# A change to a kernel

A Trainium2 kernel in Tile. Each change is traced through the code before it is run; then its result is given, and at the end why.

## The reference

~~~python
import numpy as np
import jax
import jax.numpy as jnp
def _softmax(x, axis=-1):
    return jax.nn.softmax(x, axis=axis)
def _gelu(x):
    return jax.nn.gelu(x, approximate=True)
def _silu(x):
    return jax.nn.silu(x)
def _sigmoid(x):
    return jax.nn.sigmoid(x)
def _layernorm(x, axis=-1, eps=1e-05):
    m = jnp.mean(x, axis=axis, keepdims=True)
    v = jnp.var(x, axis=axis, keepdims=True)
    return (x - m) / jnp.sqrt(v + eps)
def _scatter_add(tgt, idx, src, axis=0):
    return tgt.at[idx].add(src)
def _segment_sum(src, seg, n):
    return jax.ops.segment_sum(src, seg, n)
kernel_name = 'mk_cond_resid_d1_seqx_r2_4806c4'
def setup_inputs(seed: int=0):
    np.random.seed(seed)
    _w = jnp.asarray
    def _rec_inputs():
        import jax
        import jax.numpy as jnp
        _rk = jax.random.key(seed)
        x = 0.000341 + 1 * jax.random.normal(jax.random.fold_in(_rk, 1), (4, 1024, 512), jnp.float32)
        _lenS = 1024 - jax.random.randint(jax.random.fold_in(_rk, 7), (4,), 0, max(1, 1024 // 4) + 1, jnp.int32)
        _lenS2 = 1024 - jax.random.randint(jax.random.fold_in(_rk, 8), (4,), 0, max(1, 1024 // 4) + 1, jnp.int32)
        cond_512 = -0.003599 + 1.01223 * jax.random.normal(jax.random.fold_in(_rk, 11), (4, 256), jnp.float32)
        return (x, cond_512)
    x, cond_512 = _rec_inputs()
    def _L0_cond_setup():
        import jax, jax.numpy as jnp
        import numpy as np
        B, L, D = (8, 1024, 512)
        key = jax.random.key(seed)
        k0, k1, k2, k3 = jax.random.split(key, 4)
        hidden0 = jax.random.normal(k0, (B, D // 2), dtype=jnp.float32)
        hidden1 = jax.random.normal(k1, (B, D // 2), dtype=jnp.float32)
        x = jax.random.normal(k2, (B, L, D), dtype=jnp.float32)
        W = jax.random.normal(k3, (3 * D, D), dtype=jnp.float32) * (1.0 / np.sqrt(3 * D))
        b = jnp.zeros((D,), dtype=jnp.float32)
        return {'hidden0': hidden0, 'hidden1': hidden1, 'x': x, 'W': W, 'b': b}
    _L0_cond_all = _L0_cond_setup()
    _L0_cond_in = {k: v for k, v in _L0_cond_all.items() if k in ('W', 'b')}
    del _L0_cond_all
    return {'x': x, 'cond_512': cond_512, 'L0_cond_W': _L0_cond_in['W'], 'L0_cond_b': _L0_cond_in['b']}
def reference(x, cond_512, L0_cond_W, L0_cond_b):
    import jax
    import jax.numpy as jnp
    def _L0_cond_ref(hidden0, hidden1, x, W, b):
        import jax, jax.numpy as jnp
        import numpy as np
        B, L, D = (8, 1024, 512)
        hidden = jnp.concatenate([hidden0, hidden1], axis=-1)
        x_mean = jnp.mean(x, axis=1, keepdims=True)
        ones_L = jnp.ones((1, L, 1), dtype=x.dtype)
        fused = jnp.concatenate([x, x_mean * ones_L, hidden[:, None, :] * ones_L], axis=-1)
        relation = jax.nn.relu(jnp.einsum('bld,do->blo', fused, W) + b)
        return relation
    x = x + _L0_cond_ref(cond_512, cond_512, x, L0_cond_W, L0_cond_b)
    return x
_drawn_inputs = setup_inputs
def setup_inputs(seed=0):
    import zlib
    import numpy as np
    out = dict(_drawn_inputs(seed))
    spreads = {'L0_cond_b': (0.0, 0.1)}
    factors = {}
    for name, (base, spread) in spreads.items():
        noise = np.random.default_rng([zlib.crc32(name.encode()), seed]).standard_normal(out[name].shape)
        drawn = base * np.exp(spread * noise) if base else spread * noise
        out[name] = jnp.asarray(drawn.astype(out[name].dtype))
    for name, factor in factors.items():
        out[name] = (out[name] * factor).astype(out[name].dtype)
    return out
~~~

## The kernel

This version passes the check below.

~~~python
from contextlib import ExitStack
import concourse.bass as bass
import concourse.tile as tile
from concourse import mybir
from concourse.masks import make_identity
from concourse._compat import with_exitstack
F32 = mybir.dt.float32
F32R = mybir.dt.float32r
BF16 = mybir.dt.bfloat16
AF = mybir.ActivationFunctionType
ALU = mybir.AluOpType
AX = mybir.AxisListType
PSUM = bass.MemoryType.PSUM
N_WARM = 11
@with_exitstack
def kernel_body(
    ctx: ExitStack,
    tc: tile.TileContext,
    x: bass.AP,
    cond: bass.AP,
    W: bass.AP,
    b: bass.AP,
    out: bass.AP,
):
    nc = tc.nc
    B, L, D = x.shape
    H = cond.shape[1]
    P = 128
    Q = 32
    NQ = P // Q
    J = D // P
    KH = H // P
    T = 512
    NB = T // Q
    GR = L // T
    NG = B * GR
    HT = T // 2
    HB = NB // 2
    NZ = 6
    LEAD = 11
    const = ctx.enter_context(tc.tile_pool(name="const", bufs=1))
    zpool = ctx.enter_context(tc.tile_pool(name="zpool", bufs=NZ))
    spool = ctx.enter_context(tc.tile_pool(name="spool", bufs=J + LEAD))
    small = ctx.enter_context(tc.tile_pool(name="small", bufs=2))
    rpool = ctx.enter_context(tc.tile_pool(name="rpool", bufs=4))
    opool = ctx.enter_context(tc.tile_pool(name="opool", bufs=2))
    ps_o = ctx.enter_context(tc.tile_pool(name="ps_o", bufs=6, space=PSUM))
    ps_x = ctx.enter_context(tc.tile_pool(name="ps_x", bufs=2, space=PSUM))
    ctx.enter_context(tc.manual_schedule())
    xv = x.rearrange("r (g n t) (i d) -> (r g) i t n d", t=Q, n=NB, i=NQ)
    ov = out.rearrange("r (g n t) (i d) -> (r g) i t n d", t=Q, n=NB, i=NQ)
    Wv = W.rearrange("(s i j a) o -> s i a j o", i=NQ, j=J, a=Q)
    def quarter(i):
        return slice(i * Q, (i + 1) * Q)
    ident = const.tile([P, P], F32, name="ident")
    make_identity(nc, ident)
    zs = {}
    def load_x(g, n0=0, n1=NB, engines=(nc.sync,) * 4):
        if g not in zs:
            zs[g] = zpool.tile([P, NB, P], F32, tag="z", name=f"z{g}")
        for i in range(NQ):
            engines[i].dma_start(out=zs[g][quarter(i), n0:n1], in_=xv[g, i, :, n0:n1])
    def load_w(w, s, j0=0, j1=J, engines=(nc.sync,) * 4):
        for i in range(NQ):
            engines[i].dma_start(out=w[quarter(i), j0:j1], in_=Wv[s, i, :, j0:j1])
    both = (nc.sync, nc.sync, nc.scalar, nc.scalar)
    w_x = const.tile([P, J, D], F32, name="w_x")
    w_mean = const.tile([P, J, D], F32, name="w_mean")
    load_x(0, 0, HB, both)
    load_w(w_x, 0, 0, J // 2, both)
    load_w(w_x, 0, J // 2, J)
    c_sb = const.tile([B, H], F32, name="c_sb")
    nc.gpsimd.dma_start(out=c_sb, in_=cond)
    bT = const.tile([P, J], F32, name="bT")
    for i in range(NQ):
        nc.gpsimd.dma_start(
            out=bT[quarter(i)], in_=b.rearrange("(i j a) -> i a j", i=NQ, j=J)[i]
        )
    load_x(0, HB, NB)
    load_x(1)
    load_w(w_mean, 1)
    w_cond = const.tile([P, 2, KH * D], F32, name="w_cond")
    nc.sync.dma_start(
        out=w_cond.rearrange("p s (h o) -> p s h o", h=KH),
        in_=W[2 * D : 3 * D].rearrange("(s h p) o -> p s h o", p=P, h=KH),
    )
    for g in range(2, NZ):
        load_x(g)
    warm = const.tile([P, T], BF16, name="warm")
    nc.vector.memset(warm, 0.0)
    ones = const.tile([P, 1], F32, name="ones")
    nc.vector.memset(ones, 1.0)
    table_warm = const.tile([P, 1], F32, name="table_warm")
    nc.scalar.activation(table_warm, ones, AF.Relu)
    pw = ps_x.tile([P, T], F32, tag="aux", name="pw")
    pt = pw[:, : KH * B].rearrange("p (h b) -> p h b", h=KH)
    cT = const.tile([P, KH, B], F32, name="cT")
    def warm_up(n):
        for _ in range(n):
            nc.tensor.matmul(
                pw[:, KH * B :], lhsT=warm[:, :P], rhs=warm[:, KH * B :], start=True, stop=True
            )
    warm_up(N_WARM - 4)
    for h in range(KH):
        nc.tensor.matmul(
            pt[:, h, :], lhsT=c_sb[:, h * P : (h + 1) * P], rhs=ident[:B, :B],
            start=True, stop=True,
        )
    warm_up(4)
    quarters = const.tile([P, NQ, Q], F32, name="quarters")
    w_hi = const.tile([P, J, D], F32R, name="w_hi")
    w_lo = const.tile([P, J, D], F32R, name="w_lo")
    def given(t):
        return t.rearrange("p (i c a) -> p c i a", i=NQ, c=J)
    def reordered(t):
        return t.rearrange("p (c i a) -> p c i a", c=J, i=NQ)
    def split_w_hi(eng, j):
        out_, in_ = reordered(w_hi[:, j, :]), given(w_x[:, j, :])
        if eng is nc.scalar:
            eng.activation(out_, in_, AF.Copy)
        else:
            eng.tensor_copy(out_, in_)
    def split_w_lo(eng, j):
        eng.tensor_tensor(
            reordered(w_lo[:, j, :]),
            given(w_x[:, j, :]),
            reordered(w_hi[:, j, :].bitcast(F32)),
            ALU.subtract,
        )
    xT, hi, lo = {}, {}, {}
    NS = GR + 1
    sums = const.tile([P, B, J, NS], F32, name="sums")
    nc.gpsimd.memset(sums, 0.0)
    def prep_tiles(g):
        hi[g], lo[g] = [], []
    def turn(g, j, t0=0, t1=T):
        if not t0:
            if g > 1:
                xT[g, j] = ps_x.tile([P, T], F32, tag="aux", name=f"xT{g}_{j}")
            elif not j:
                first = opool.tile([P, J, T], F32, tag="o", name=f"xT{g}")
                for k in range(J):
                    xT[g, k] = first[:, k, :]
            hi[g].append(spool.tile([P, T], F32R, tag="hi", name=f"hi{g}_{j}"))
            lo[g].append(spool.tile([P, T], F32R, tag="lo", name=f"lo{g}_{j}"))
        nc.vector.transpose(
            xT[g, j][:, t0:t1].rearrange("p (n t) -> p n t", t=Q),
            zs[g][:, t0 // Q : t1 // Q, j * Q : (j + 1) * Q],
        )
    def split_hi(g, j, t0=0, t1=T):
        r, s = divmod(g, GR)
        if t0:
            s = NS - 1
        nc.scalar.activation(
            hi[g][j][:, t0:t1], xT[g, j][:, t0:t1], AF.Copy,
            accum_out=sums[:, r, j, s : s + 1],
        )
    def split_lo(g, j, t0=0, t1=T):
        nc.vector.tensor_tensor(
            lo[g][j][:, t0:t1], xT[g, j][:, t0:t1], hi[g][j][:, t0:t1].bitcast(F32),
            ALU.subtract,
        )
    wc = const.tile([P, KH * D], F32, name="wc")
    parts, totals = {}, {}
    def cond_weights(eng):
        eng.tensor_tensor(wc, w_cond[:, 0, :], w_cond[:, 1, :], ALU.add)
    def weigh_cond(r):
        terms = parts[r]
        for k in range(KH):
            nc.scalar.activation(
                terms[:, J + k, :], wc[:, k * D : (k + 1) * D], AF.Copy,
                scale=cT[:, k, r : r + 1],
            )
    def total(r):
        tot = small.tile([P, J], F32, tag="tot", name=f"tot{r}")
        nc.vector.tensor_reduce(tot, sums[:, r], AX.X, ALU.add)
        nc.vector.tensor_scalar(tot, tot, 1.0 / L, None, ALU.mult)
        totals[r] = tot
    def weigh_mean(r):
        parts[r] = small.tile([P, J + KH, D], F32, tag="terms", bufs=1, name=f"terms{r}")
        for j in range(J):
            nc.scalar.activation(
                parts[r][:, j, :], w_mean[:, j, :], AF.Copy, scale=totals[r][:, j : j + 1]
            )
    def add_up(r, eng):
        t = parts[r]
        eng.tensor_tensor(t[:, 0:2, :], t[:, 0:2, :], t[:, 2:4, :], ALU.add)
        eng.tensor_tensor(t[:, 0, :], t[:, 0, :], t[:, 1, :], ALU.add)
        for k in range(KH):
            eng.tensor_tensor(t[:, 0, :], t[:, 0, :], t[:, J + k, :], ALU.add)
    def add_partitions(r):
        terms = parts[r]
        turned = terms[:, 1, :]
        nc.vector.transpose(turned, terms[:, 0, :])
        s = small.tile([P, D // Q], F32, tag="s", name=f"s{r}")
        nc.vector.tensor_reduce(s, turned.rearrange("p (k a) -> p k a", a=Q), AX.X, ALU.add)
        parts[r] = s
    biases = {}
    def bias_term(r):
        pb = ps_x.tile([P, NQ, J], F32, tag="aux", name=f"pb{r}")
        nc.tensor.matmul(
            pb.rearrange("p i c -> p (i c)"), lhsT=quarters.rearrange("p i a -> p (i a)"),
            rhs=parts.pop(r), start=True, stop=True,
        )
        t = small.tile([P, J], F32, tag="bias", name=f"bias{r}")
        for i in range(NQ):
            q = quarter(i)
            nc.vector.tensor_tensor(t[q], pb[q, i, :], bT[q], ALU.add)
        biases[r] = t
    def bank(g, c):
        return ps_o.tile([P, T], F32, tag="po", name=f"po{g}_{c}")
    def passes(g):
        return ((w_hi, hi[g]), (w_lo, hi[g]), (w_hi, lo[g]))
    def product(po, g, c, t0=0, t1=T):
        n = 0
        for w, v in passes(g):
            for j in range(J):
                nc.tensor.matmul(
                    po[:, t0:t1], lhsT=w[:, j, c * P : (c + 1) * P], rhs=v[j][:, t0:t1],
                    start=(n == 0), stop=(n == 3 * J - 1),
                )
                n += 1
    def product_in_order(pos, order, t0, t1):
        for n, (w, v, j) in enumerate(order):
            for c in range(J):
                nc.tensor.matmul(
                    pos[c][:, t0:t1], lhsT=w[:, j, c * P : (c + 1) * P], rhs=v[j][:, t0:t1],
                    start=(n == 0), stop=(n == len(order) - 1),
                )
    outs, ys = {}, {}
    def keep(g, c, po):
        y = rpool.tile([P, T], F32, tag="kept", name=f"kept{g}_{c}")
        nc.scalar.activation(y, po, AF.Copy)
        return y
    def relu(g, c, po, t0=0, t1=T):
        y = rpool.tile([P, T], F32, tag="y", name=f"y{g}_{c}_{t0}")
        nc.scalar.activation(
            y[:, t0:t1], po[:, t0:t1], AF.Relu, bias=biases[g // GR][:, c : c + 1]
        )
        ys[g, c, t0] = y
    def turn_back(g, c, t0=0, t1=T):
        if g not in outs:
            outs[g] = opool.tile([P, NB, P], F32, tag="o", name=f"o{g}")
        nc.vector.transpose(
            outs[g][:, t0 // Q : t1 // Q, c * Q : (c + 1) * Q],
            ys.pop((g, c, t0))[:, t0:t1].rearrange("p (n t) -> p n t", t=Q),
        )
    def add_x(eng, g, n0, n1, c=None):
        d = slice(0, P) if c is None else slice(c * Q, (c + 1) * Q)
        o = outs[g][:, n0:n1, d]
        eng.tensor_tensor(o, o, zs[g][:, n0:n1, d], ALU.add)
    def store(g, n0=0, n1=NB, engines=(nc.sync,) * 4):
        for i in range(NQ):
            engines[i].dma_start(out=ov[g, i, :, n0:n1], in_=outs[g][quarter(i), n0:n1])
    prep_tiles(0)
    prep_tiles(1)
    for j in range(J):
        turn(0, j, 0, HT)
        split_hi(0, j, 0, HT)
    split_w_hi(nc.vector, 0)
    split_w_hi(nc.scalar, 1)
    split_lo(0, 0, 0, HT)
    split_lo(0, 1, 0, HT)
    split_w_hi(nc.vector, 3)
    split_w_hi(nc.scalar, 2)
    split_lo(0, 2, 0, HT)
    split_lo(0, 3, 0, HT)
    for j in range(J):
        split_w_lo(nc.vector if j < J // 2 else nc.gpsimd, j)
    for j in range(J):
        turn(0, j, HT, T)
        split_hi(0, j, HT, T)
    for j in range(J):
        split_lo(0, j, HT, T)
    nc.vector.tensor_copy(cT, pt)
    pos = [bank(0, c) for c in range(J)]
    product_in_order(
        pos,
        [(w_hi, hi[0], 0), (w_hi, hi[0], 1), (w_hi, lo[0], 0), (w_hi, lo[0], 1)]
        + [(w_hi, hi[0], 3), (w_hi, hi[0], 2), (w_hi, lo[0], 3), (w_hi, lo[0], 2)]
        + [(w_lo, hi[0], j) for j in range(J)],
        0, HT,
    )
    for j in range(J):
        turn(1, j)
        split_hi(1, j)
    split_lo(1, 0)
    total(0)
    for j in range(1, J):
        split_lo(1, j)
    delta = small.tile([P, Q], F32, tag="delta", bufs=1, name="delta")
    nc.vector.tensor_reduce(
        delta, ident.rearrange("p (i a) -> p a i", i=NQ), AX.X, ALU.add
    )
    nc.vector.tensor_copy(quarters, delta.unsqueeze(1).to_broadcast([P, NQ, Q]))
    product_in_order(pos, [(w, v, j) for w, v in passes(0) for j in range(J)], HT, T)
    cond_weights(nc.vector)
    weigh_mean(0)
    kept = [keep(0, c, pos[c]) for c in range(J)]
    weigh_cond(0)
    add_up(0, nc.gpsimd)
    waiting = [(0, c, kept[c]) for c in range(J)]
    in_sbuf = {(0, c) for c in range(J)}
    ready, turned = [], []
    todo = [(g, j) for g in range(2, NG) for j in range(J)]
    at = {2 * J - 1: [lambda: add_partitions(0), lambda: bias_term(0)]}
    def split_turned(step):
        while turned:
            g, j = turned.pop(0)
            split_lo(g, j)
            if g % GR == GR - 1:
                r = g // GR
                if j == J - 1:
                    total(r)
                    weigh_mean(r)
                    weigh_cond(r)
                    add_up(r, nc.gpsimd)
                    at[step + 5] = [lambda: add_partitions(r), lambda: bias_term(r)]
    def turn_back_ready():
        while ready:
            g, c = ready.pop(0)
            turn_back(g, c)
            if c == J - 1:
                add_x(nc.gpsimd, g, 0, HB)
                add_x(nc.gpsimd, g, HB, NB)
                store(g)
                if g + NZ < NG:
                    load_x(g + NZ)
    for g in range(1, NG - 1):
        for c in range(J):
            step = g * J + c
            po = bank(g, c)
            product(po, g, c)
            fresh = []
            while waiting and waiting[0][0] // GR in biases and len(fresh) < 2:
                g1, c1, po1 = waiting.pop(0)
                relu(g1, c1, po1)
                fresh.append((g1, c1))
            new = 0
            while todo and new < 2 and todo[0][0] * J + todo[0][1] <= step + LEAD:
                g1, c1 = todo.pop(0)
                if c1 == 0:
                    prep_tiles(g1)
                turn(g1, c1)
                split_hi(g1, c1)
                split_turned(step)
                turned.append((g1, c1))
                new += 1
            if not new:
                split_turned(step)
            if step in at:
                split_turned(step)
            for f in at.pop(step, []):
                f()
            turn_back_ready()
            ready += fresh
            held = [n for n, (g1, c1, po1) in enumerate(waiting) if not (g1, c1) in in_sbuf]
            if len(held) > 4:
                g1, c1, po1 = waiting[held[0]]
                waiting[held[0]] = (g1, c1, keep(g1, c1, po1))
                in_sbuf.add((g1, c1))
            waiting.append((g, c, po))
    g = NG - 1
    for t0 in (0, HT):
        n0, n1 = t0 // Q, (t0 + HT) // Q
        for c in range(J):
            po = bank(g, c)
            product(po, g, c, t0, t0 + HT)
            turn_back_ready()
            for f in at.pop(g * J + c, []) if not t0 else []:
                f()
            while waiting:
                g1, c1, po1 = waiting.pop(0)
                relu(g1, c1, po1)
                turn_back_ready()
                ready.append((g1, c1))
            turn_back_ready()
            relu(g, c, po, t0, t0 + HT)
            turn_back(g, c, t0, t0 + HT)
            add_x(nc.vector if t0 and c == J - 1 else nc.gpsimd, g, n0, n1, c)
        store(g, n0, n1, (nc.sync, nc.sync, nc.sync, nc.gpsimd) if t0 else (nc.sync,) * 4)
_INS = ["x", "cond_512", "L0_cond_W", "L0_cond_b"]
_OUTS = [((4, 1024, 512), "float32")]
def kernel(**inputs):
    import numpy as _np
    import concourse.bacc as _bacc
    import concourse.tile as _tile
    from concourse import mybir as _mybir
    from concourse.bass_utils import run_bass_kernel_spmd as _run
    nc = _bacc.Bacc("TRN2", target_bir_lowering=False, num_devices=1)
    arrays, args = {}, []
    for name in _INS:
        a = _np.ascontiguousarray(inputs[name])
        arrays[f"in_{name}_dram"] = a
        args.append(nc.dram_tensor(f"in_{name}_dram", a.shape, _mybir.dt.from_np(a.dtype), kind="ExternalInput").ap())
    for i, (shape, dtype) in enumerate(_OUTS):
        dt = _mybir.dt.from_np(_np.dtype(dtype))
        args.append(nc.dram_tensor(f"out_{i}_dram", shape, dt, kind="ExternalOutput").ap())
    with _tile.TileContext(nc) as tc:
        kernel_body(tc, *args)
    r = _run(nc, [arrays], core_ids=[0])
    return r.results[0]["out_0_dram"]
~~~

## The check

Each version is built for the chip and then run in the instruction-level simulator with its race detector on. The run must end, and the outputs must be finite and agree with the reference within bounds. A version can fail by a data race, a semaphore race, a deadlock, NaN or inf, wrong values, a read of memory that it has not written, or a refusal by the build. The simulator fills memory that was never written with NaN and refuses most reads of bytes that still belong to an earlier tile. Tile gives a tile its slot at its first write; tiles of one tag take their slots in the order in which the code first writes them, while other ready work may be reordered; a deadlock over slots is found when the kernel is built.

## Change 1, to the kernel above

~~~diff
--- before.py
+++ after.py
@@ -39,11 +39,12 @@
     NZ = 6
     LEAD = 11
     const = ctx.enter_context(tc.tile_pool(name="const", bufs=1))
+    wpool = ctx.enter_context(tc.tile_pool(name="wpool", bufs=1))
     zpool = ctx.enter_context(tc.tile_pool(name="zpool", bufs=NZ))
-    spool = ctx.enter_context(tc.tile_pool(name="spool", bufs=J + LEAD))
+    spool = ctx.enter_context(tc.tile_pool(name="spool", bufs=J + LEAD + 2))
     small = ctx.enter_context(tc.tile_pool(name="small", bufs=2))
     rpool = ctx.enter_context(tc.tile_pool(name="rpool", bufs=4))
-    opool = ctx.enter_context(tc.tile_pool(name="opool", bufs=2))
+    opool = ctx.enter_context(tc.tile_pool(name="opool", bufs=3))
     ps_o = ctx.enter_context(tc.tile_pool(name="ps_o", bufs=6, space=PSUM))
     ps_x = ctx.enter_context(tc.tile_pool(name="ps_x", bufs=2, space=PSUM))
     ctx.enter_context(tc.manual_schedule())
@@ -64,7 +65,7 @@
         for i in range(NQ):
             engines[i].dma_start(out=w[quarter(i), j0:j1], in_=Wv[s, i, :, j0:j1])
     both = (nc.sync, nc.sync, nc.scalar, nc.scalar)
-    w_x = const.tile([P, J, D], F32, name="w_x")
+    w_x = wpool.tile([P, J, D], F32, tag="w", name="w_x")
     w_mean = const.tile([P, J, D], F32, name="w_mean")
     load_x(0, 0, HB, both)
     load_w(w_x, 0, 0, J // 2, both)
@@ -79,13 +80,6 @@
     load_x(0, HB, NB)
     load_x(1)
     load_w(w_mean, 1)
-    w_cond = const.tile([P, 2, KH * D], F32, name="w_cond")
-    nc.sync.dma_start(
-        out=w_cond.rearrange("p s (h o) -> p s h o", h=KH),
-        in_=W[2 * D : 3 * D].rearrange("(s h p) o -> p s h o", p=P, h=KH),
-    )
-    for g in range(2, NZ):
-        load_x(g)
     warm = const.tile([P, T], BF16, name="warm")
     nc.vector.memset(warm, 0.0)
     ones = const.tile([P, 1], F32, name="ones")
@@ -165,7 +159,8 @@
     def cond_weights(eng):
         eng.tensor_tensor(wc, w_cond[:, 0, :], w_cond[:, 1, :], ALU.add)
     def weigh_cond(r):
-        terms = parts[r]
+        terms = small.tile([P, J + KH, D], F32, tag="terms", bufs=1, name=f"terms{r}")
+        parts[r] = terms
         for k in range(KH):
             nc.scalar.activation(
                 terms[:, J + k, :], wc[:, k * D : (k + 1) * D], AF.Copy,
@@ -176,9 +171,8 @@
         nc.vector.tensor_reduce(tot, sums[:, r], AX.X, ALU.add)
         nc.vector.tensor_scalar(tot, tot, 1.0 / L, None, ALU.mult)
         totals[r] = tot
-    def weigh_mean(r):
-        parts[r] = small.tile([P, J + KH, D], F32, tag="terms", bufs=1, name=f"terms{r}")
-        for j in range(J):
+    def weigh_mean(r, j0=0, j1=J):
+        for j in range(j0, j1):
             nc.scalar.activation(
                 parts[r][:, j, :], w_mean[:, j, :], AF.Copy, scale=totals[r][:, j : j + 1]
             )
@@ -228,10 +222,6 @@
                     start=(n == 0), stop=(n == len(order) - 1),
                 )
     outs, ys = {}, {}
-    def keep(g, c, po):
-        y = rpool.tile([P, T], F32, tag="kept", name=f"kept{g}_{c}")
-        nc.scalar.activation(y, po, AF.Copy)
-        return y
     def relu(g, c, po, t0=0, t1=T):
         y = rpool.tile([P, T], F32, tag="y", name=f"y{g}_{c}_{t0}")
         nc.scalar.activation(
@@ -267,6 +257,13 @@
     split_lo(0, 3, 0, HT)
     for j in range(J):
         split_w_lo(nc.vector if j < J // 2 else nc.gpsimd, j)
+    w_cond = wpool.tile([P, 2, KH * D], F32, tag="w", name="w_cond")
+    nc.sync.dma_start(
+        out=w_cond.rearrange("p s (h o) -> p s h o", h=KH),
+        in_=W[2 * D : 3 * D].rearrange("(s h p) o -> p s h o", p=P, h=KH),
+    )
+    for g in range(2, NZ):
+        load_x(g)
     for j in range(J):
         turn(0, j, HT, T)
         split_hi(0, j, HT, T)
@@ -295,12 +292,13 @@
     nc.vector.tensor_copy(quarters, delta.unsqueeze(1).to_broadcast([P, NQ, Q]))
     product_in_order(pos, [(w, v, j) for w, v in passes(0) for j in range(J)], HT, T)
     cond_weights(nc.vector)
+    kept = opool.tile([P, J, T], F32, tag="o", name="kept")
+    for c in range(J):
+        nc.scalar.activation(kept[:, c, :], pos[c], AF.Copy)
+    weigh_cond(0)
     weigh_mean(0)
-    kept = [keep(0, c, pos[c]) for c in range(J)]
-    weigh_cond(0)
     add_up(0, nc.gpsimd)
-    waiting = [(0, c, kept[c]) for c in range(J)]
-    in_sbuf = {(0, c) for c in range(J)}
+    waiting = [(0, c, kept[:, c, :]) for c in range(J)]
     ready, turned = [], []
     todo = [(g, j) for g in range(2, NG) for j in range(J)]
     at = {2 * J - 1: [lambda: add_partitions(0), lambda: bias_term(0)]}
@@ -310,18 +308,21 @@
             split_lo(g, j)
             if g % GR == GR - 1:
                 r = g // GR
-                if j == J - 1:
+                if j == 1:
+                    weigh_cond(r)
+                elif j == J - 1:
                     total(r)
-                    weigh_mean(r)
-                    weigh_cond(r)
-                    add_up(r, nc.gpsimd)
+                    weigh_mean(r, 0, J // 2)
+                    at[step + 1] = [
+                        lambda: weigh_mean(r, J // 2, J), lambda: add_up(r, nc.gpsimd)
+                    ]
                     at[step + 5] = [lambda: add_partitions(r), lambda: bias_term(r)]
     def turn_back_ready():
         while ready:
             g, c = ready.pop(0)
             turn_back(g, c)
             if c == J - 1:
-                add_x(nc.gpsimd, g, 0, HB)
+                add_x(nc.gpsimd if g % GR else nc.vector, g, 0, HB)
                 add_x(nc.gpsimd, g, HB, NB)
                 store(g)
                 if g + NZ < NG:
@@ -354,11 +355,6 @@
                 f()
             turn_back_ready()
             ready += fresh
-            held = [n for n, (g1, c1, po1) in enumerate(waiting) if not (g1, c1) in in_sbuf]
-            if len(held) > 4:
-                g1, c1, po1 = waiting[held[0]]
-                waiting[held[0]] = (g1, c1, keep(g1, c1, po1))
-                in_sbuf.add((g1, c1))
             waiting.append((g, c, po))
     g = NG - 1
     for t0 in (0, HT):
~~~

### Trace

1. Hunks in diff order.
- Pools: `wpool` is added (one buffer, tag `w`). `spool` goes from 15 to 17 buffers per tag, `opool` from 2 to 3.
- `w_x` moves to `wpool` tag `w`. The `w_cond` load and `load_x(2..5)` move from before the warm-up to after the `split_w_lo` calls, and `w_cond` takes tag `w`.
- `weigh_cond` now creates the `terms` tile (tag `terms`, `bufs=1`). `weigh_mean` takes a j range and no longer creates it.
- `keep` goes, with tag `kept`. The prologue `kept` becomes one `opool` tile, tag `o`, shape [128,4,512].
- `split_turned` calls `weigh_cond(r)` at j == 1, half of `weigh_mean` at j == 3, and puts the other half and `add_up` in `at[step + 1]`.
- One `add_x` moves to vector for even g. The `held` block goes, so PSUM tag `po` is no longer relieved early.

2. Space, per partition. `spool` adds 2 tags × 2 × 2 KiB = 8 KiB and `opool` adds 8 KiB. Tag `kept` frees 4 × 2 KiB = 8 KiB, and sharing `w_x` with `w_cond` frees 8 KiB (4·512·4 bytes equals 2·1024·4 bytes). The net is 0.

3. Does `w_cond` land on `w_x` while `w_x` is still read? The readers of `w_x` are `split_w_hi` and `split_w_lo`, all emitted before the new DMA. The slot passes at the release of `w_x`, so the sync DMA waits for them. Those readers need only earlier loads. `load_x(2..5)` queue behind the DMA, and the first reader of group 2 is `turn(2,0)` at step 4. The name `w_cond` is bound before `cond_weights(nc.vector)` runs. This closes.

4. Tag `o` with three slots: xT0, xT1, `kept`, then o0 in slot 0. xT0's last reader is the second-half `split_lo(0, j)`, well before `turn_back(0,0)` at step 9. o1 takes xT1's slot, o2 takes `kept`'s slot; the `kept` slices are read by `relu` at steps 8 and 9. This closes.

5. Does removing `held` starve `po`? Banks are 6. Prologue `pos` take 0–3 and are released by the copies into `kept`; 1_0 and 1_1 take 4 and 5, 1_2 to 2_1 take 0–3 by step 9. At step 10, 2_2 needs the bank of 1_0, whose `relu(1, 0, ...)` is emitted after `product` in the same step. That `relu` needs `biases[0]`, whose matmul is at step 7, and a `y` slot freed by `turn_back(0,0)` at step 9. Neither needs the step 10 product. The tensor queue waits for ScalarE without a cycle. At step 13 the sixth bank is 3_1, and 2_0 and 2_1 are released there. PSUM closes.

6. Loop schedule for `todo`: limit is step + 11. Step 4 turns (2,0),(2,1); step 5 (2,2),(2,3); step 6 (3,0),(3,1); step 7 (3,2),(3,3). Steps 8 and 9 turn group 4, step 10 turns (5,0),(5,1), then one tile per step: (5,2) at 11, (5,3) at 12.

7. Can `terms1` get its single slot when `weigh_cond(1)` first writes it? At step 7, after `turn(3,2)` and `split_hi(3,2)`, `split_turned` pops (3,1): `split_lo(3,1)`, then `if j == 1: weigh_cond(r)`. `terms0` still has a later user: `add_partitions(0)`, in `at[7]`, run at the end of step 7. So ScalarE's `weigh_cond(1)` must wait for VectorE's `add_partitions(0)`.

8. What must VectorE do before `add_partitions(0)`? Emission in step 7 goes on: `turn(3,3)`, `split_hi(3,3)`, `split_lo(3,2)`. Then `if step in at: split_turned(step)` pops (3,3): `split_lo(3,3)`, `total(1)`, `weigh_mean(1, 0, 2)`. Only then come `add_partitions(0)` and `bias_term(0)`.
- ScalarE order: `split_hi(3,2)`, `weigh_cond(1)`, `split_hi(3,3)`.
- VectorE order: `turn(3,3)`, `split_lo(3,2)`, `split_lo(3,3)`, `total(1)`, `add_partitions(0)`.
`split_lo(3,3)` reads `hi[3][3]`, which `split_hi(3,3)` writes, and `total(1)` reads its `accum_out`. So `split_hi(3,3)` sits behind `weigh_cond(1)`, which waits for `add_partitions(0)`, which sits behind `split_lo(3,3)`, which waits for `split_hi(3,3)`. The Trainium skill states that the ScalarE and VectorE queues are strict FIFO, so in emitted order this is a cycle.

9. The earlier code also wrote `terms1` before `add_partitions(0)`: `weigh_mean(1)` followed the pop of (3,3). There ScalarE had already issued `split_hi(3,3)`, and `total(1)` on VectorE did not need `weigh_mean(1)`, so the wait ended. Moving the first write up to j == 1 puts a needed `split_hi` behind it. That is the difference.

10. Could reordering undo it? If the build may move the ready `split_hi(3,3)` ahead of the blocked `weigh_cond(1)`, the cycle opens, since data alone does not close it. The kernel enters `tc.manual_schedule()`, whose name points to emitted order per engine; its lines are not printed.

11. The next trip: (5,1) is popped at step 11, so `weigh_cond(2)` precedes `add_partitions(1)` in `at[12]`. At step 12 the forced `split_turned` pops (5,3), and `split_lo(5,3)` needs `split_hi(5,3)` behind `weigh_cond(2)`. The same cycle stands. For r = 3, (7,1) is popped at step 19, after `add_partitions(2)` at step 17, which is free.

12. Remaining places. The lambdas in `at[step + 1]` take `r` from their own call's frame, and no later pop in that call changes it. `at[8]`, `at[13]`, `at[22]` do not collide with `at[12]`, `at[17]`, `at[26]`. `parts[r]` exists before `weigh_mean` in every trip, the prologue included. `add_x` on vector has SBUF operands only.

13. Weighing. Space, PSUM and the `w` and `o` tags close. The single `terms` slot, claimed at j == 1, forms a wait cycle between ScalarE and VectorE at step 7 in emitted order, and it is met first. The forecast is a deadlock, most likely found by the build; the doubt is whether ready work may pass the blocked write.

Verdict before the run: it deadlocks (chance of passing: 27 in 100).

### Result

The version deadlocked.

~~~text
DeadlockException: Deadlock detected!
Tile terms1_452 (needed by I-453, InstActivation from kernel.py::165) is waiting for a slot of tag 'terms' of pool 'small' (bufs=1); all of that tag's slots are held by terms0_348.
If the tiles on a line above must be live at the same time, raise bufs= for their tag or give some of them another tag.
  line 395, in kernel: with _tile.TileContext(nc) as tc:
~~~

## Trying a fix

Steps 7 and 8 found it: `terms1_452` waits for `terms0_348` in the one slot of `terms` (bufs=1), at I-453 of `weigh_cond(1)`. A repair must emit every `split_hi` of the odd group first; a second slot would cost 12 KiB. Step 11's case moves too.

~~~diff
--- before.py
+++ after.py
@@ -309,5 +309,5 @@
             if g % GR == GR - 1:
                 r = g // GR
-                if j == 1:
+                if j == J // 2:
                     weigh_cond(r)
                 elif j == J - 1:
~~~

At step 7 the pop of (3,2) follows `split_hi(3,3)`, so ScalarE blocks in `weigh_cond(1)` only after feeding `split_lo(3,3)` and `total(1)`; VectorE then reaches `add_partitions(0)`. Step 12 has the same order for (5,2), and at step 20 the slot is already free. No space is added. The total is about 199 to 200 KiB. What remains is a later fault that the build had not reached, such as the `po` banks without `held`; counted by step, they close. Chance of passing: 86 in 100.

The patched version passed the check.

The pass confirms that the build orders the patched version and that its outputs agree; it was not run on a chip. The patch cures the fault. It keeps `weigh_cond` ahead of `total`, one pop later than the change wanted. "A repair must emit every `split_hi` of the odd group first" is too strong: emitting `add_partitions` of the earlier `r` before the claim of `terms` also breaks the cycle.

## Why change 1 failed

A tile's first write in a full slot waits for the last user of the tile that holds it. In a queue kept in emitted order, everything behind that write waits too, so neither the last user nor anything ahead of it in its own queue may need any of that. The message gives the slot and its holder; the emission order in the code gives the rest. Before the change, the late claim, behind the last `split_hi` of the odd group, protected these lines.

On a chip. The build stops while the instructions are being ordered, so no program exists and nothing reaches a chip.

The trace in hindsight. Step 8 decided it, with step 7 giving the slot and its last user; step 9 correctly says why the earlier order ended. Step 10 rested on a guess about whether `tc.manual_schedule()` keeps emitted order. The result settles that doubt for this case: the ready `split_hi(3,3)` did not get past the blocked activation. The second cycle, named in step 11 for r = 2, recounts correctly but was not reached, since the build stopped at `terms1`. The patched version lacks it, because `weigh_cond(2)` now follows `split_hi(5,3)` in step 12.

To carry over. When a change moves the first write of a single-buffer tile earlier under a manual schedule, check that the previous tile's last user is emitted before it, or that neither this user nor any work ahead of it in its own queue needs something queued behind that write.
